# A change to a kernel

A Trainium2 kernel in Tile for eight cores. Each change is traced through the code before it is run; then its result is given, and at the end why.

## The inputs

The reference program's inputs, by name, type and shape, before any split over the cores:

~~~text
L0_attn_x: bfloat16 [8, 512, 128]
L0_ffn_gate_weight: bfloat16 [64, 128]
L0_ffn_e_bias: bfloat16 [64]
L0_ffn_w1: bfloat16 [64, 64, 128]
L0_ffn_w2: bfloat16 [64, 128, 64]
L0_ffn_w3: bfloat16 [64, 64, 128]
L0_ffn_shared_gate: bfloat16 [128, 128]
L0_ffn_shared_up: bfloat16 [128, 128]
L0_ffn_shared_down: bfloat16 [128, 128]
~~~

## The kernel

This version passes the check below.

~~~python
import ml_dtypes
import numpy as np
import concourse.bass as bass
from concourse import mybir
BF = mybir.dt.bfloat16
FP16 = mybir.dt.float16
F32 = mybir.dt.float32
ACT = mybir.ActivationFunctionType
ALU = mybir.AluOpType
AX = mybir.AxisListType
GROUPS = [list(range(8))]
def input_shard_spec():
    a = ("core_a", "core_b", "hbm")
    return {
        "L0_attn_x": (a, None, None),
        "L0_ffn_w1": (a, None, None),
        "L0_ffn_w2": (a, None, None),
        "L0_ffn_w3": (a, None, None),
    }
def kernel(tc, ins, outs):
    nc = tc.nc
    x, gate, ebias = ins["L0_attn_x"], ins["L0_ffn_gate_weight"], ins["L0_ffn_e_bias"]
    w1, w2, w3 = ins["L0_ffn_w1"], ins["L0_ffn_w2"], ins["L0_ffn_w3"]
    sg, su, sd = ins["L0_ffn_shared_gate"], ins["L0_ffn_shared_up"], ins["L0_ffn_shared_down"]
    out = outs[0]
    bf = ml_dtypes.bfloat16
    ident = np.eye(128, dtype=np.float32)
    p = np.arange(128)
    before = (p[:, None] < p[None, :]).astype(np.float32)
    cb_np = np.concatenate([before] * 3 + [before + ident] * 4, axis=1).astype(bf)
    tiny = np.broadcast_to(-(np.arange(64) + 1) * 1e-20, (128, 64)).astype(np.float32)
    hmask = (p[:, None] // 8 == np.arange(16)[None, :]).astype(np.float32)
    ca_np = np.concatenate([ident.astype(bf), hmask.view(bf), hmask.astype(bf)], axis=1)
    cf_np = np.concatenate([tiny, ident], axis=1).astype(np.float32)
    lt_np = -(np.arange(9)[None, :] < np.arange(8)[:, None]).astype(np.float32)
    lt_np[:, 8] = 128.5
    ca_d = nc.inline_tensor(ca_np, name="ca_tab")
    cb_d = nc.inline_tensor(cb_np, name="cb_tab")
    cf_d = nc.inline_tensor(cf_np, name="cf_tab")
    lt_d = nc.inline_tensor(lt_np, name="lt_tab")
    wk_d = nc.dram_tensor("wk_dram", [64, 512], BF)
    xh_d = nc.dram_tensor("xh_dram", [16, 512, 8], BF)
    from contextlib import ExitStack
    BANK = 2048
    with ExitStack() as es:
        cp = es.enter_context(tc.sbuf_pool(name="const", bufs=1))
        wp = es.enter_context(tc.sbuf_pool(name="work", bufs=2))
        fb = es.enter_context(tc.sbuf_pool(name="fb", bufs=1))
        pp = es.enter_context(tc.psum_pool(name="pp", bufs=1))
        def ptile(shape, dt, tag, bank, bufs=1):
            return pp.tile(shape, dt, name=tag, tag=tag, offset=bank * BANK, bufs=bufs)
        def rt(shape, dt=F32):
            return ptile(shape, dt, f"rt{flip[0]}", 7 - flip[0])
        flip = [0]
        nmh = cp.tile([128, 1], F32, name="nmh")
        nc.gpsimd.memset(nmh[:], -0.5)
        euler = cp.tile([128, 1], F32, name="euler")
        nc.gpsimd.memset(euler[:], float(np.e))
        zero = cp.tile([128, 512], BF, name="zero")
        nc.vector.memset(zero[:], 0.0)
        def warm(n, width=512):
            pz = ptile([128, 512], F32, "po", 6)
            for _ in range(n):
                nc.tensor.matmul(pz[:, 0:width], zero[:, 0:128], zero[:, 0:width], start=True, stop=True)
        ones = cp.tile([128, 1], BF, name="ones")
        nc.gpsimd.memset(ones[:], 1.0)
        mean_w = cp.tile([128, 1], BF, name="mean_w")
        nc.gpsimd.memset(mean_w[:], 1.0 / 512)
        xm = cp.tile([128, 4, 16, 128], BF, name="xm")
        nc.vector.memset(xm[:, 0, 8:16], 0.0)
        nc.vector.memset(xm[:, 1], 0.0)
        nc.gpsimd.memset(xm[:, 2:4], 0.0)
        warm(5)
        ca = cp.tile([128, 176], BF, name="ca")
        nc.scalar.dma_start(out=ca[:], in_=ca_d[:, :])
        x_sb = cp.tile([128, 4, 128], BF, name="x_sb")
        nc.sync.dma_start(out=x_sb[:], in_=x[0].rearrange("(p k) d -> p k d", k=4))
        cf = cp.tile([128, 192], F32, name="cf")
        nc.sync.dma_start(out=cf[:], in_=cf_d[:, :])
        idb = ca[:, 0:128]
        hmb = ca[:, 160:176]
        hm = ca[:, 128:160].bitcast(F32)
        tiny_t, idf = cf[:, 0:64], cf[:, 64:192]
        graw = cp.tile([64, 128], BF, name="graw")
        nc.sync.dma_start(out=graw[:], in_=gate[:, :])
        w13raw = cp.tile([128, 2, 4, 128], BF, name="w13raw")
        w2raw = cp.tile([128, 8, 64], BF, name="w2raw")
        nc.sync.dma_start(out=w13raw[:, 0], in_=w1.rearrange("e f h -> (e f) h").rearrange("(q p) h -> p q h", p=128))
        nc.sync.dma_start(out=w13raw[:, 1], in_=w3.rearrange("e f h -> (e f) h").rearrange("(q p) h -> p q h", p=128))
        nc.sync.dma_start(out=w2raw[:], in_=w2.rearrange("e h f -> h e f"))
        eb_b = cp.tile([128, 64], BF, name="eb_b")
        nc.sync.dma_start(out=eb_b[:], in_=ebias[:].unsqueeze(0).broadcast_to([128, 64]))
        sraw = cp.tile([128, 3, 128], BF, name="sraw")
        nc.sync.dma_start(out=sraw[:, 0], in_=sg[:, :])
        nc.sync.dma_start(out=sraw[:, 1], in_=su[:, :])
        nc.sync.dma_start(out=sraw[:, 2], in_=sd[:, :])
        cb = cp.tile([128, 896], BF, name="cb")
        nc.sync.dma_start(out=cb[:], in_=cb_d[:, 0:896])
        ust = cb[:, 0:896]
        pid = nc.sync.partition_id()
        lt = cp.tile([64, 9], F32, name="lt")
        nc.sync.dma_start(out=lt[:], in_=lt_d[bass.ds(pid, 1), :].broadcast_to([64, 9]))
        xT = cp.tile([128, 512], BF, name="xT")
        pts2 = [ptile([128, 256], BF, "tt", 4, 2) for _ in range(2)]
        for k in range(4):
            nc.tensor.transpose(pts2[k // 2][:, (k % 2) * 128 : (k % 2 + 1) * 128], x_sb[:, k], idb)
        pmu = rt([128, 1])
        for k in range(4):
            nc.tensor.matmul(pmu[:], x_sb[:, k], mean_w[:], start=(k == 0), stop=(k == 3))
        nc.vector.tensor_copy(xT[:, 0:256], pts2[0][:])
        nc.scalar.copy(xT[:, 256:512], pts2[1][:])
        wbc = cp.tile([128, 32, 512], BF, name="wbc")
        xsq = wbc[:, 31]
        nc.scalar.activation(xsq, xT[:], ACT.Square)
        def mask(eng, s, h):
            eng.tensor_scalar(xm[:, s, h], xT[:, s * 128 : (s + 1) * 128], hm[:, h : h + 1], None, ALU.mult)
        for h in list(range(8, 16)) + list(range(8)):
            s0 = 0 if h >= 8 else 1
            nc.sync.dma_start(
                out=xm[8 * h : 8 * h + 8, s0:4, h],
                in_=xT[8 * h : 8 * h + 8, s0 * 128 : 512].rearrange("p (s t) -> p s t", t=128),
            )
        for h in range(2):
            mask(nc.vector, 0, h)
        warm(2)
        musum = cp.tile([128, 1], F32, name="musum")
        muf = cp.tile([128, 16], F32, name="muf")
        mub = cp.tile([128, 2, 16], BF, name="mub")
        nc.vector.tensor_copy(musum[:], pmu[:])
        nc.vector.tensor_scalar(muf[:], hm, musum[:], None, ALU.mult)
        nc.vector.tensor_copy(mub[:, 0], muf[:])
        nc.vector.tensor_tensor(mub[:, 1], muf[:], mub[:, 0], ALU.subtract)
        mu2 = cp.tile([128, 16], BF, name="mu2")
        nc.gpsimd.tensor_tensor(mu2[:], mub[:, 0], mub[:, 0], ALU.mult)
        for h in range(2, 8):
            mask(nc.vector, 0, h)
        scr = wbc[:, 24:30].bitcast(F32).rearrange("p (c a) b -> p c (a b)", a=2)
        sco, prd, slow = scr[:, 0], scr[:, 1], scr[:, 2].rearrange("p (s d) -> p s d", s=4)
        bad = cp.tile([128, 64], BF, name="bad")
        badr = cp.tile([128, 1], BF, name="badr")
        c156 = cp.tile([128, 128], BF, name="c156")
        nc.gpsimd.memset(c156[:], 156.0)
        flag = cp.tile([128, 1], mybir.dt.int32, name="flag")
        nc.gpsimd.memset(slow, 0.0)
        mone = cp.tile([128, 1], F32, name="mone")
        nc.gpsimd.memset(mone[:], -1.0)
        def range_check(pnrm):
            for k in range(4):
                nc.tensor.matmul(pnrm[:, k], xsq[:, k * 128 : (k + 1) * 128], hmb, start=True, stop=False)
                nc.tensor.matmul(pnrm[:, k], c156[:], mu2[:], start=False, stop=True)
            nc.vector.tensor_scalar(bad[:], pnrm[:].rearrange("p k h -> p (k h)"), 75.0, 0.0, ALU.is_gt, ALU.add, accum_out=badr[:])
        def range_flag():
            pf = rt([128, 1])
            nc.tensor.matmul(pf[:], c156[:], badr[:], start=True, stop=True)
            nc.vector.tensor_copy(flag[:], pf[:])
        def slow_attention():
            rv = nc.gpsimd.value_load(flag[0:1, 0:1], min_val=0, max_val=156 * 128 * 64)
            with tc.If(rv > 0):
                g = nc.gpsimd
                kb = wbc[:, 0:8].rearrange("p a (b d) -> p (a b) d", d=8)
                kc = wbc[:, 8:24].bitcast(F32).rearrange("p (d a) b -> p d (a b)", a=2)
                def tree(v, n, op):
                    while n > 1:
                        n //= 2
                        if op == ALU.add:
                            g.tensor_tensor(v[..., 0:n], v[..., 0:n], v[..., n : 2 * n], ALU.add)
                        else:
                            g.tensor_tensor(v[..., 0:n], v[..., 0:n], v[..., n : 2 * n], ALU.subtract)
                            g.tensor_scalar(v[..., 0:n], v[..., 0:n], 0.0, None, ALU.max)
                            g.tensor_tensor(v[..., 0:n], v[..., 0:n], v[..., n : 2 * n], ALU.add)
                g.dma_start(out=xh_d.rearrange("h (k p) d -> p k h d", p=128)[:, 0], in_=x_sb[:, 0].rearrange("p (h d) -> p h d", d=8))
                for k in range(1, 4):
                    g.dma_start(out=xh_d.rearrange("h (k p) d -> p k h d", p=128)[:, k], in_=x_sb[:, k].rearrange("p (h d) -> p h d", d=8))
                for h in range(16):
                    g.dma_start(out=kb, in_=xh_d[h : h + 1].broadcast_to([128, 512, 8]))
                    km = fb.tile([128, 8], F32, name="km")
                    g.tensor_copy(kc, kb.rearrange("p k d -> p d k"))
                    tree(kc, 512, ALU.add)
                    g.tensor_scalar(km[:], kc[:, :, 0], 1.0 / 512, None, ALU.mult)
                    g.tensor_tensor(kc, kb.rearrange("p k d -> p d k"), km[:].unsqueeze(2).broadcast_to([128, 8, 512]), ALU.subtract)
                    q = fb.tile([128, 8], F32, name="q")
                    o8 = fb.tile([128, 8], F32, name="o8")
                    for s in range(4):
                        g.tensor_tensor(q[:], x_sb[:, s, h * 8 : h * 8 + 8], km[:], ALU.subtract)
                        g.tensor_scalar(sco, kc[:, 0], q[:, 0:1], None, ALU.mult)
                        for d in range(1, 8):
                            g.tensor_scalar(prd, kc[:, d], q[:, d : d + 1], None, ALU.mult)
                            g.tensor_tensor(sco, sco, prd, ALU.add)
                        g.tensor_copy(prd, sco)
                        tree(prd, 512, ALU.max)
                        g.tensor_scalar(sco, sco, prd[:, 0:1], -87.0, ALU.subtract, ALU.max)
                        g.tensor_tensor(sco, euler[:].broadcast_to([128, 512]), sco, ALU.pow)
                        for d in range(8):
                            g.tensor_tensor(prd, sco, kb[:, :, d], ALU.mult)
                            tree(prd, 512, ALU.add)
                            g.tensor_copy(o8[:, d : d + 1], prd[:, 0:1])
                        tree(sco, 512, ALU.add)
                        g.tensor_tensor(sco[:, 0:1], sco[:, 0:1], mone[:], ALU.pow)
                        g.tensor_scalar(slow[:, s, h * 8 : h * 8 + 8], o8[:], sco[:, 0:1], None, ALU.mult)
        V = cp.tile([128, 64, 9], FP16, name="V")
        ck = cp.tile([128, 64], F32, name="ck")
        PE = {mybir.EngineType.PE}
        def prep_values():
            pkey = rt([128, 4, 16])
            for k in range(4):
                for c in range(2):
                    nc.tensor.matmul(pkey[:, k], xT[:, k * 128 : (k + 1) * 128], mub[:, c], start=(c == 0), stop=(c == 1))
            pnrm = ptile([128, 4, 16], F32, "tt", 4, 2)
            nc.scalar.activation(ck[:], pkey[:].rearrange("p k h -> p (k h)"), ACT.Exp, scale=-1.0)
            nc.vector.tensor_copy(V[:, :, 8], ck[:])
            nc.vector.tensor_tensor(
                V[:, :, 0:8],
                x_sb[:].rearrange("p k (h d) -> p (k h) d", d=8),
                ck[:].unsqueeze(2).broadcast_to([128, 64, 8]),
                ALU.mult,
            )
            range_check(pnrm)
        wmine = cp.tile([128, 3, 512], BF, name="wmine")
        wall = cp.tile([128, 8, 3, 512], BF, name="wall")
        sT = cp.tile([128, 3, 128], BF, name="sT")
        gT = cp.tile([128, 64], F32, name="gT")
        ebp = cp.tile([128, 64], F32, name="ebp")
        def prep_weights():
            for m in range(3):
                ptw = rt([128, 512], BF)
                for q in range(4):
                    src = w13raw[:, m, q] if m < 2 else w2raw[:].rearrange("p e f -> p (e f)")[:, q * 128 : (q + 1) * 128]
                    nc.tensor.transpose(ptw[:, q * 128 : (q + 1) * 128], src, idb)
                    if q == 1:
                        yield
                nc.vector.tensor_copy(wmine[:, m], ptw[:])
                yield
            pts = rt([128, 512], BF)
            for m in range(3):
                nc.tensor.transpose(pts[:, m * 128 : (m + 1) * 128], sraw[:, m], idb)
            nc.tensor.transpose(pts[:, 384:448], graw[:], idb[0:64, 0:64])
            yield
            nc.vector.tensor_copy(sT[:], pts[:, 0:384].rearrange("p (a b) -> p a b", a=3))
            nc.vector.tensor_copy(gT[:], pts[:, 384:448])
            nc.vector.tensor_scalar(ebp[:], eb_b[:], 0.5, None, ALU.add)
            yield
            with tc.collective(replica_groups=GROUPS, shared_outs=[wall[:]], sems=1) as cc:
                (recv,) = cc.sems
                cc.remote_dma_broadcast_einops(
                    wall[:].rearrange("p r m f -> p r (m f)"),
                    wmine[:].rearrange("p m f -> p (m f)"),
                    remote_sem=recv,
                    repeat="R p f -> S p R f",
                )
                yield
                cc.wait_inc(recv, 16, acquire=[wall[:]])
            yield
        x1 = cp.tile([128, 4, 128], F32, name="x1")
        x1T = cp.tile([128, 512], BF, name="x1T")
        Msel = cp.tile([128, 4, 64], BF, name="Msel")
        wTs = cp.tile([64, 512], F32, name="wTs")
        estash = cp.tile([128, 6, 16, 128], BF, name="estash")
        stash_ix = {(1, 0): 0, (2, 0): 1, (3, 0): 2, (2, 1): 3, (3, 1): 4, (3, 2): 5}
        def ln_stats(src):
            st = wp.tile([128, 6], F32, name="st")
            nc.vector.bn_stats(st[:], src)
            return ln_rest(st)
        def ln_rest(st):
            mv = wp.tile([128, 2], F32, name="mv", bufs=3)
            nc.vector.bn_aggr(mv[:], st[:])
            ve = wp.tile([128, 1], F32, name="ve")
            rs = wp.tile([128, 1], F32, name="rs", bufs=3)
            nc.gpsimd.tensor_scalar(ve[:], mv[:, 1:2], 1.0, 1e-5, ALU.mult, ALU.add)
            nc.gpsimd.tensor_tensor(rs[:], ve[:], nmh[:], ALU.pow)
            return mv, rs
        def layernorm(dst, src):
            mv, rs = ln_stats(src)
            nc.vector.tensor_scalar(dst, src, mv[:, 0:1], rs[:], ALU.subtract, ALU.mult)
        units = [(s_, h0, nh) for s_, nh in ((0, 2), (1, 2), (2, 4), (3, 8)) for h0 in range(0, 16, nh)]
        def scores(s, h0, nh):
            nk = 4 - s
            w = nh * 128
            ps = ptile([128, 1024], F32, "S", 0, 2)
            for jj in range(nk):
                for c in range(0, w, 512):
                    c1 = min(w, c + 512)
                    nc.tensor.matmul(
                        ps[:, jj * w + c : jj * w + c1],
                        xT[:, (s + jj) * 128 : (s + jj + 1) * 128],
                        xm[:, s, h0 : h0 + nh].rearrange("p h t -> p (h t)")[:, c:c1],
                        start=True,
                        stop=True,
                    )
            es_t = wp.tile([128, 1024], BF, name="es_t", bufs=5)
            nc.scalar.activation(es_t[:, 0 : nk * w], ps[:, 0 : nk * w], ACT.Exp)
            return es_t
        def keep_transposed(s, h0, nh, es_t):
            nk = 4 - s
            if nk == 1:
                return
            ptt = ptile([128, nk - 1, nh, 128], BF, "tt", 4, 2)
            for jj in range(1, nk):
                for i in range(nh):
                    nc.tensor.transpose(ptt[:, jj - 1, i], es_t[:, (jj * nh + i) * 128 : (jj * nh + i + 1) * 128], idb)
            i0 = stash_ix[(s + 1, s)]
            nc.vector.tensor_copy(estash[:, i0 : i0 + nk - 1, h0 : h0 + nh], ptt[:])
        def pv(s, h0, nh, es_t, po):
            for i in range(nh):
                h = h0 + i
                for j in range(4):
                    lhs = (
                        es_t[:, ((j - s) * nh + i) * 128 : ((j - s) * nh + i + 1) * 128]
                        if j >= s
                        else estash[:, stash_ix[(s, j)], h]
                    )
                    nc.tensor.matmul(po[:, h], lhs, V[:, j * 16 + h], start=(j == 0), stop=(j == 3))
        def route(s, po):
            rc = wp.tile([128, 16], F32, name="rc")
            nc.vector.reciprocal(rc[:], po[:, :, 8])
            yield None
            att = wp.tile([128, 128], F32, name="att")
            nc.vector.tensor_tensor(
                att[:].rearrange("p (h d) -> p h d", d=8),
                po[:, :, 0:8],
                rc[:].unsqueeze(2).broadcast_to([128, 16, 8]),
                ALU.mult,
            )
            yield None
            nc.vector.copy_predicated(att[:], flag[:].broadcast_to([128, 128]), slow[:, s])
            yield None
            yield 0
            ys = wp.tile([128, 128], F32, name="ys", bufs=3)
            nc.vector.tensor_tensor(ys[:], att[:], x_sb[:, s], ALU.add)
            yield None
            st = wp.tile([128, 6], F32, name="st")
            nc.vector.bn_stats(st[:], ys[:])
            yield None
            mv, rs = ln_rest(st)
            yield 1
            nc.vector.tensor_scalar(x1[:, s], ys[:], mv[:, 0:1], rs[:], ALU.subtract, ALU.mult)
            yield None
            yield 2
            p1 = ptile([128, 128], F32, "U", 0, 4) if s == 1 else rt([128, 128])
            nc.tensor.transpose(p1[:], x1[:, s], idf)
            yield 3
            x1Tf = wp.tile([128, 128], F32, name="x1Tf")
            nc.scalar.copy(x1Tf[:], p1[:])
            nc.scalar.copy(x1T[:, s * 128 : (s + 1) * 128], p1[:])
            yield 4
            pl = ptile([128, 64], F32, "U", 0, 4) if s == 1 else rt([128, 64])
            nc.tensor.matmul(pl[:], x1Tf[:], gT[:], start=True, stop=True)
            th = wp.tile([128, 64], F32, name="th", bufs=4)
            nc.scalar.activation(th[:], pl[:], ACT.Tanh, scale=0.5)
            sc = wp.tile([128, 64], F32, name="sc", bufs=4)
            nc.gpsimd.tensor_scalar(sc[:], th[:], 0.5, 0.5, ALU.mult, ALU.add)
            yield 5
            sfc = wp.tile([128, 64], F32, name="sfc", bufs=3)
            nc.vector.scalar_tensor_tensor(sfc[:], th[:], 0.5, ebp[:], ALU.mult, ALU.add)
            yield None
            m8 = wp.tile([128, 8, 8], F32, name="m8")
            for gidx in range(8):
                nc.vector.max(m8[:, gidx], sfc[:, gidx * 8 : (gidx + 1) * 8])
                yield None
            gs = wp.tile([128, 8], F32, name="gs")
            nc.vector.tensor_tensor(gs[:], m8[:, :, 0], m8[:, :, 1], ALU.add)
            yield None
            gm = wp.tile([128, 8], F32, name="gm")
            nc.vector.max(gm[:], gs[:])
            yield None
            yield 6
            tmp = wp.tile([128, 64], F32, name="tmp", bufs=4)
            nc.vector.scalar_tensor_tensor(
                tmp[:].rearrange("p (a b) -> p a b", b=8),
                gs[:].unsqueeze(2).broadcast_to([128, 8, 8]),
                gm[:, 3:4],
                sfc[:].rearrange("p (a b) -> p a b", b=8),
                ALU.is_ge,
                ALU.mult,
            )
            yield None
            nc.vector.tensor_tensor(tmp[:], tmp[:], tiny_t, ALU.add)
            yield None
            t8 = wp.tile([128, 8], F32, name="t8", bufs=4)
            nc.vector.max(t8[:], tmp[:])
            yield None
            nc.vector.tensor_scalar(Msel[:, s], tmp[:], t8[:, 7:8], None, ALU.is_ge)
            yield None
            yield 7
            wu = wp.tile([128, 64], F32, name="wu", bufs=4)
            den = wp.tile([128, 1], F32, name="den", bufs=4)
            nc.vector.scalar_tensor_tensor(wu[:], tmp[:], t8[:, 7:8], sc[:], ALU.is_ge, ALU.mult, accum_out=den[:])
            yield None
            nc.vector.tensor_scalar(den[:], den[:], 1e-20, 0.4, ALU.add, ALU.mult)
            yield None
            nc.vector.reciprocal(den[:], den[:])
            yield None
            (nc.gpsimd if s == 0 else nc.vector).tensor_scalar(wu[:], wu[:], den[:], None, ALU.mult)
            yield 8
            pw = rt([64, 128])
            nc.tensor.transpose(pw[:], wu[:], idf)
            yield 9
            nc.scalar.copy(wTs[:, s * 128 : (s + 1) * 128], pw[:])
            yield 10
        def run(b, stage):
            flip[0] = 1 if b == 3 else 0 if b == 2 else flip[0]
            while done[b] < stage:
                got = next(R[b])
                if got is not None:
                    done[b] = got
        def chase(first, second):
            while done[first[0]] < first[1]:
                for b, stage in (first, second):
                    if done[b] < stage:
                        flip[0] = 1 if b == 3 else 0 if b == 2 else flip[0]
                        got = next(R[b])
                        if got is not None:
                            done[b] = got
        done = {}
        prs = cp.tile([128, 17, 2, 512], BF, name="prs")
        def wtile(j, m):
            return sT[:, m] if j == 32 else wall[:, j // 4, m, (j % 4) * 128 : (j % 4 + 1) * 128]
        ffn_units = [(q, t) for t in range(2) for q in range(17)]
        gu = {}
        def ffn_mm(k, fill=0):
            q, t = ffn_units[k]
            tok = slice(256 * t, 256 * t + 256)
            n = 2 if q < 16 else 1
            pair = []
            for m in range(2):
                pm = ptile([128, 2, 256], F32, "G", 4, 2) if m == 0 else ptile([128, 2, 256], F32, "U", 0, 4) if k < 26 else ptile([128, 2, 256], F32, "UL", 0, 3)
                for _ in range(fill):
                    nc.tensor.matmul(pm[:].rearrange("p a b -> p (a b)"), zero[:, 0:128], zero[:], start=True, stop=True)
                for i in range(n):
                    nc.tensor.matmul(pm[:, i], wtile(2 * q + i, m), x1T[:, tok], start=True, stop=True)
                pair.append(pm)
            gu[k] = pair
        halves = {}
        def ffn_act(k, kind):
            n = 2 if ffn_units[k][0] < 16 else 1
            pg, pu = gu.pop(k)
            sl = wp.tile([128, 2, 256], BF, name="sl", bufs=8)
            nc.scalar.activation(sl[:, 0:n], pg[:, 0:n], ACT.Silu)
            if kind != "D":
                ub = wp.tile([128, 2, 256], BF, name="ub", bufs=6)
                nc.scalar.copy(ub[:, 0:n], pu[:, 0:n])
                pu = ub
            halves[k] = sl, pu, kind
        def ffn_mul(k):
            q, t = ffn_units[k]
            n = 2 if q < 16 else 1
            sl, pu, kind = halves.pop(k)
            (nc.gpsimd if kind == "P" else nc.vector).tensor_tensor(
                prs[:, q, 0:n, 256 * t : 256 * t + 256], pu[:, 0:n], sl[:, 0:n], ALU.mult
            )
        warm_act = cp.tile([128, 1], F32, name="warm_act")
        pws = prep_weights()
        R = {}
        plan = {
            8: [(0, 0)], 9: [(0, 1)], 10: [(0, 2)], 11: [(0, 4)], 12: [(0, 5)], 13: [(0, 6)], 14: [(0, 7)], 15: [(0, 8)],
            16: [(1, 0)], 17: [(1, 1)], 18: [(1, 2), (0, 10)],
        }
        mixed = {mybir.EngineType.PE, mybir.EngineType.Activation, mybir.EngineType.DVE, mybir.EngineType.Pool}
        with tc.manual_schedule(engines=mixed):
            ets = {0: scores(*units[0])}
            ets[1] = scores(*units[1])
            prep_values()
            po = {}
            for n in range(21):
                if n == 5:
                    slow_attention()
                if n + 2 < len(units):
                    ets[n + 2] = scores(*units[n + 2])
                if n < len(units):
                    keep_transposed(*units[n], ets[n])
                if n > 0:
                    u = units[n - 1]
                    if u[1] == 0:
                        flip[0] = u[0] % 2
                        po[u[0]] = ptile([128, 16, 9], F32, f"po{flip[0]}", 6 + flip[0])
                    pv(*u, ets.pop(n - 1), po[u[0]])
                    if n == 1:
                        range_flag()
                    for _ in range({2: 1, 3: 1, 4: 1, 5: 1, 6: 1, 7: 1, 8: 2, 9: 1, 20: 1}.get(n, 0)):
                        next(pws)
                    if units[n][0] != u[0]:
                        R[u[0]], done[u[0]] = route(u[0], po[u[0]]), -1
                for b, stage in plan.get(n, []):
                    run(b, stage)
            def mm(*ks):
                for k in ks:
                    ffn_mm(k)
            flip[0] = 1
            po[3] = ptile([128, 16, 9], F32, "po1", 7)
            R[3], done[3] = route(3, po[3]), -1
            pv(*units[20], ets.pop(20), po[3])
            run(1, 3)
            nc.scalar.activation(warm_act[:], nmh[:], ACT.Silu)
            run(1, 4)
            pv(*units[21], ets.pop(21), po[3])
            run(1, 5)
            mm(0)
            run(2, 1)
            A, M = ffn_act, ffn_mul
            chase((3, 0), (1, 7))
            run(2, 2)
            chase((3, 1), (1, 7))
            mm(1)
            A(0, "P")
            M(0)
            mm(2)
            A(1, "P")
            run(2, 4)
            mm(3)
            A(2, "P")
            run(1, 7)
            M(1)
            run(3, 2)
            run(2, 5)
            mm(4)
            A(3, "P")
            run(3, 4)
            M(2)
            mm(5)
            run(1, 8)
            run(2, 6)
            A(4, "P")
            M(3)
            run(3, 5)
            mm(6)
            A(5, "P")
            M(4)
            flip[0] = 0
            run(1, 10)
            mm(7)
            A(6, "P")
            M(5)
            chase((3, 7), (2, 7))
            mm(8)
            A(7, "P")
            M(6)
            flip[0] = 0
            pc = ptile([64, 512], F32, "po", 6)
            def cumsum(s):
                nc.tensor.matmul(pc[:], Msel[:, s], ust[:, 384 - 128 * s : 896 - 128 * s], start=(s == 0), stop=(s == 3))
            for s in range(2):
                cumsum(s)
            mm(9)
            A(8, "D")
            mm(10)
            A(9, "D")
            pn = rt([64, 1])
            for s in range(4):
                nc.tensor.matmul(pn[:], Msel[:, s], ones[:], start=(s == 0), stop=(s == 3))
            cmine = cp.tile([64, 1], F32, name="cmine")
            nc.vector.tensor_copy(cmine[:], pn[:])
            call = cp.tile([64, 9, 1], F32, name="call")
            nc.gpsimd.memset(call[:, 8], 1.0)
            with tc.collective(replica_groups=GROUPS, shared_outs=[call[:, 0:8]], sems=1) as cc:
                (recv,) = cc.sems
                cc.remote_dma_broadcast_einops(call[:, 0:8], cmine[:], remote_sem=recv, repeat="R p f -> S p R f")
                M(7)
                run(2, 8)
                run(3, 8)
                cumsum(2)
                cumsum(3)
                flip[0] = 0
                run(2, 10)
                mm(11)
                A(10, "D")
                M(8)
                flip[0] = 0
                for _ in range(2):
                    next(R[3])
                M(9)
                mm(12)
                A(11, "D")
                M(10)
                cc.wait_inc(recv, 16, acquire=[call[:, 0:8]])
            cl = cp.tile([64, 9], F32, name="cl")
            thr = cp.tile([64, 1], F32, name="thr")
            nc.vector.scalar_tensor_tensor(
                cl[:], call[:].rearrange("p r f -> p (r f)"), 1.0, lt[:], ALU.mult, ALU.mult, accum_out=thr[:]
            )
            wk = cp.tile([64, 512], BF, name="wk")
            nc.vector.scalar_tensor_tensor(wk[:], pc[:], thr[:], wTs[:], ALU.is_le, ALU.mult)
            nc.sync.dma_start(out=wk_d[:, :], in_=wk[:])
            for t in range(2):
                for q0, q1 in ((0, 3), (3, 8), (8, 16)):
                    for h in range(2):
                        nc.sync.dma_start(
                            out=wbc[64 * h : 64 * h + 64, 2 * q0 : 2 * q1, 256 * t : 256 * t + 256],
                            in_=wk_d[4 * q0 : 4 * q1, 256 * t : 256 * t + 256]
                            .rearrange("(j e) t -> e j t", e=2)[h]
                            .unsqueeze(0)
                            .broadcast_to([64, 2 * (q1 - q0), 256]),
                        )
            fin = cp.tile([128, 4, 128], BF, name="fin")
            every = cp.tile([128, 2, 8, 2, 128], BF, name="every")
            def weigh(q, t, pool):
                tok = slice(256 * t, 256 * t + 256)
                (nc.gpsimd if pool else nc.vector).tensor_tensor(
                    prs[:, q, :, tok], prs[:, q, :, tok], wbc[:, 2 * q : 2 * q + 2, tok], ALU.mult
                )
            def open_acc(blocks, bank):
                acc = ptile([128, len(blocks), 128], F32, f"pacc{bank}", bank)
                for n, b in enumerate(blocks):
                    nc.tensor.matmul(acc[:, n], idf, x1[:, b], start=(n == 0), stop=False, skip_group_check=True)
                return acc
            def ffn_out(q, t, blocks, acc, last=False):
                for i in range(2 if q < 16 else 1):
                    for n, s in enumerate(blocks):
                        lhs = prs[:, q, i, 256 * t + s * 128 : 256 * t + (s + 1) * 128]
                        nc.tensor.matmul(acc[:, n], lhs, wtile(2 * q + i, 2), start=False, stop=last, skip_group_check=True)
            def finish(acc, blocks, on_act):
                k = len(blocks)
                mv2 = wp.tile([128, 2, 2], F32, name="mv2")
                st2 = wp.tile([128, 2, 6], F32, name="st2")
                for i in range(k):
                    nc.vector.bn_stats(st2[:, i], acc[:, i])
                for i in range(k):
                    nc.vector.bn_aggr(mv2[:, i], st2[:, i])
                rs2 = wp.tile([128, 2], F32, name="rs2")
                if on_act:
                    nc.scalar.activation(rs2[:, 0:k], mv2[:, 0:k, 1], ACT.Sqrt, bias=eps[:])
                    nc.vector.reciprocal(rs2[:, 0:k], rs2[:, 0:k])
                else:
                    nc.gpsimd.tensor_scalar(rs2[:, 0:k], mv2[:, 0:k, 1], 1.0, 1e-5, ALU.mult, ALU.add)
                    nc.gpsimd.tensor_tensor(rs2[:, 0:k], rs2[:, 0:k], nmh[:].broadcast_to([128, k]), ALU.pow)
                return acc, blocks, mv2, rs2
            def normalise(part):
                acc, blocks, mv2, rs2 = part
                for i, b in enumerate(blocks):
                    nc.vector.tensor_scalar(fin[:, b], acc[:, i], mv2[:, i, 0:1], rs2[:, i : i + 1], ALU.subtract, ALU.mult)
            def send(cc, b0, n, sem):
                cc.remote_dma_broadcast_einops(
                    every[:, b0 // 2, :, b0 % 2 : b0 % 2 + n].rearrange("p r b d -> p r (b d)"),
                    fin[:, b0 : b0 + n].rearrange("p b d -> p (b d)"),
                    remote_sem=sem,
                    repeat="R p f -> S p R f",
                )
            def store(t):
                nc.sync.dma_start(
                    out=out.rearrange("r (p k) d -> p r k d", k=4)[:, :, 2 * t : 2 * t + 2], in_=every[:, t]
                )
            eps = cp.tile([128, 1], F32, name="eps")
            nc.gpsimd.memset(eps[:], 1e-5)
            jobs = [(q, t) for t in range(2) for q in range(16)]
            accs = {}
            made = [0]
            spent = {0: 0, 3: 0}
            def job(pool):
                if made[0] < 32:
                    weigh(*jobs[made[0]], pool)
                    made[0] += 1
            def outs(upto, upto3):
                while spent[0] < min(upto, 32):
                    q, t = jobs[spent[0]]
                    if q == 0 and t == 0:
                        accs[0] = open_acc((0, 1), 7)
                        ffn_out(16, 0, (0, 1), accs[0])
                    elif q == 0:
                        accs[2] = open_acc((2,), 6)
                        accs[3] = open_acc((3,), 3)
                    ffn_out(q, t, (0, 1) if t == 0 else (0,), accs[2 * t], t == 0 and q == 15)
                    spent[0] += 1
                while spent[3] < min(upto3, spent[0]):
                    q, t = jobs[spent[3]]
                    if t == 1:
                        ffn_out(q, 1, (1,), accs[3])
                    spent[3] += 1
            M(11)
            start = 23
            part = None
            wait = 0
            with ExitStack() as late:
                for k in range(12, 34):
                    u = k - start
                    if k + 1 < 34:
                        mm(k + 1)
                    A(k, ("DDDDDPDDDDD" + "CCCCCCCCCCC")[k - 12])
                    M(k)
                    if u >= 0:
                        if u % 4 != 3:
                            job(True)
                        job(False)
                        if u % 3 != 2:
                            job(False)
                        outs(made[0] - 4, made[0] - 4)
                    if part is not None and wait == 0:
                        normalise(part)
                        cc = late.enter_context(tc.collective(replica_groups=GROUPS, shared_outs=[every[:, 0]], sems=1))
                        send(cc, 0, 2, cc.sems[0])
                        part, wait = None, -1
                    if wait > 0:
                        wait -= 1
                    if part is None and wait == 0 and spent[0] >= 16:
                        part, wait = finish(accs[0], (0, 1), False), 2
                if part is not None:
                    normalise(part)
                    cc = late.enter_context(tc.collective(replica_groups=GROUPS, shared_outs=[every[:, 0]], sems=1))
                    send(cc, 0, 2, cc.sems[0])
                nc.scalar.activation(warm_act[:], eps[:], ACT.Sqrt)
                while made[0] < 32:
                    job(False)
                outs(32, 26)
                ffn_out(16, 1, (0,), accs[2], True)
                outs(32, 32)
                ffn_out(16, 1, (1,), accs[3], True)
                cc.wait_inc(cc.sems[0], 16, acquire=[every[:, 0]])
            store(0)
            p2 = finish(accs[2], (2,), True)
            normalise(p2)
            with tc.collective(replica_groups=GROUPS, shared_outs=[every[:, 1]], sems=1) as cc:
                send(cc, 2, 1, cc.sems[0])
                p3 = finish(accs[3], (3,), True)
                normalise(p3)
                send(cc, 3, 1, cc.sems[0])
                cc.wait_inc(cc.sems[0], 32, acquire=[every[:, 1]])
            store(1)
~~~

## The check

Each version is built for the chip and then run in the instruction-level simulator with its race detector on. The run must end, and the outputs must be finite and agree with the reference within bounds. A version can fail by a data race, a semaphore race, a deadlock, NaN or inf, wrong values, a read of memory that it has not written, or a refusal by the build. The simulator fills memory that was never written with NaN and refuses most reads of bytes that still belong to an earlier tile. Tile gives a tile its slot at its first write; tiles of one tag take their slots in the order in which the code first writes them, while other ready work may be reordered; a deadlock over slots is found when the kernel is built. The race detector takes semaphore waits and drains, with what follows from them, as order. Queue order serves between TensorE's matmuls and transposes, except in the row-tile case below; on another engine it does not order a compute instruction's write after an earlier compute instruction's read, whatever the distance. It also counts as data races, when nothing orders them, two engines on one PSUM bank and 32-partition quadrant, reads included; two matmuls from different row tiles of one tiling mode into one bank and quadrant; and two Pool instructions in which different Q7 cores both read or both write the same 16 partitions, the cores being counted from each operand's start partition. A wait on an engine's compute instruction covers its earlier compute instructions. Most reads of SBUF or PSUM bytes last written under another tensor's name are refused, padding included.

## Change 1, to the kernel above

~~~diff
--- before.py
+++ after.py
@@ -299,8 +299,8 @@
                     nc.tensor.transpose(ptt[:, jj - 1, i], es_t[:, (jj * nh + i) * 128 : (jj * nh + i + 1) * 128], idb)
             i0 = stash_ix[(s + 1, s)]
             nc.vector.tensor_copy(estash[:, i0 : i0 + nk - 1, h0 : h0 + nh], ptt[:])
-        def pv(s, h0, nh, es_t, po):
-            for i in range(nh):
+        def pv(s, h0, nh, es_t, po, i0=0, i1=None):
+            for i in range(i0, i1 or nh):
                 h = h0 + i
                 for j in range(4):
                     lhs = (
@@ -322,7 +322,6 @@
             )
             yield None
             nc.vector.copy_predicated(att[:], flag[:].broadcast_to([128, 128]), slow[:, s])
-            yield None
             yield 0
             ys = wp.tile([128, 128], F32, name="ys", bufs=3)
             nc.vector.tensor_tensor(ys[:], att[:], x_sb[:, s], ALU.add)
@@ -333,7 +332,6 @@
             mv, rs = ln_rest(st)
             yield 1
             nc.vector.tensor_scalar(x1[:, s], ys[:], mv[:, 0:1], rs[:], ALU.subtract, ALU.mult)
-            yield None
             yield 2
             p1 = ptile([128, 128], F32, "U", 0, 4) if s == 1 else rt([128, 128])
             nc.tensor.transpose(p1[:], x1[:, s], idf)
@@ -361,7 +359,6 @@
             yield None
             gm = wp.tile([128, 8], F32, name="gm")
             nc.vector.max(gm[:], gs[:])
-            yield None
             yield 6
             tmp = wp.tile([128, 64], F32, name="tmp", bufs=4)
             nc.vector.scalar_tensor_tensor(
@@ -379,7 +376,6 @@
             nc.vector.max(t8[:], tmp[:])
             yield None
             nc.vector.tensor_scalar(Msel[:, s], tmp[:], t8[:, 7:8], None, ALU.is_ge)
-            yield None
             yield 7
             wu = wp.tile([128, 64], F32, name="wu", bufs=4)
             den = wp.tile([128, 1], F32, name="den", bufs=4)
@@ -402,14 +398,12 @@
                 got = next(R[b])
                 if got is not None:
                     done[b] = got
-        def chase(first, second):
-            while done[first[0]] < first[1]:
-                for b, stage in (first, second):
-                    if done[b] < stage:
-                        flip[0] = 1 if b == 3 else 0 if b == 2 else flip[0]
-                        got = next(R[b])
-                        if got is not None:
-                            done[b] = got
+        def seq(order):
+            for b in map(int, order.replace(" ", "")):
+                flip[0] = 1 if b == 3 else 0
+                got = next(R[b])
+                if got is not None:
+                    done[b] = got
         done = {}
         prs = cp.tile([128, 17, 2, 512], BF, name="prs")
         def wtile(j, m):
@@ -430,16 +424,22 @@
                 pair.append(pm)
             gu[k] = pair
         halves = {}
-        def ffn_act(k, kind):
+        def ffn_silu(k):
             n = 2 if ffn_units[k][0] < 16 else 1
-            pg, pu = gu.pop(k)
             sl = wp.tile([128, 2, 256], BF, name="sl", bufs=8)
-            nc.scalar.activation(sl[:, 0:n], pg[:, 0:n], ACT.Silu)
+            nc.scalar.activation(sl[:, 0:n], gu[k][0][:, 0:n], ACT.Silu)
+            halves[k] = sl
+        def ffn_up(k, kind):
+            n = 2 if ffn_units[k][0] < 16 else 1
+            pu = gu.pop(k)[1]
             if kind != "D":
                 ub = wp.tile([128, 2, 256], BF, name="ub", bufs=6)
                 nc.scalar.copy(ub[:, 0:n], pu[:, 0:n])
                 pu = ub
-            halves[k] = sl, pu, kind
+            halves[k] = halves[k], pu, kind
+        def ffn_act(k, kind):
+            ffn_silu(k)
+            ffn_up(k, kind)
         def ffn_mul(k):
             q, t = ffn_units[k]
             n = 2 if q < 16 else 1
@@ -487,63 +487,52 @@
             flip[0] = 1
             po[3] = ptile([128, 16, 9], F32, "po1", 7)
             R[3], done[3] = route(3, po[3]), -1
-            pv(*units[20], ets.pop(20), po[3])
-            run(1, 3)
+            A, M = ffn_act, ffn_mul
+            pv(*units[20], ets[20], po[3], 0, 3)
+            seq("1")
+            pv(*units[20], ets.pop(20), po[3], 3)
+            seq("11")
             nc.scalar.activation(warm_act[:], nmh[:], ACT.Silu)
-            run(1, 4)
             pv(*units[21], ets.pop(21), po[3])
-            run(1, 5)
-            mm(0)
-            run(2, 1)
-            A, M = ffn_act, ffn_mul
-            chase((3, 0), (1, 7))
-            run(2, 2)
-            chase((3, 1), (1, 7))
-            mm(1)
+            seq("2222 1 2121 3131313")
+            mm(0, 1)
             A(0, "P")
+            ffn_silu(1)
+            seq("2 313 111111")
+            mm(2)
+            seq("2")
+            mm(3)
+            seq("2")
+            ffn_up(1, "P")
+            seq("2")
+            ffn_silu(2)
+            seq("3 121")
+            seq("3")
+            seq("3")
+            ffn_up(2, "P")
             M(0)
-            mm(2)
-            A(1, "P")
-            run(2, 4)
-            mm(3)
-            A(2, "P")
-            run(1, 7)
+            seq("3")
+            mm(4)
             M(1)
-            run(3, 2)
-            run(2, 5)
-            mm(4)
             A(3, "P")
-            run(3, 4)
+            mm(5)
             M(2)
-            mm(5)
-            run(1, 8)
-            run(2, 6)
             A(4, "P")
-            M(3)
-            run(3, 5)
-            mm(6)
-            A(5, "P")
-            M(4)
-            flip[0] = 0
-            run(1, 10)
-            mm(7)
-            A(6, "P")
-            M(5)
-            chase((3, 7), (2, 7))
-            mm(8)
-            A(7, "P")
-            M(6)
-            flip[0] = 0
+            seq("22222222 22 3 2323323323 33")
             pc = ptile([64, 512], F32, "po", 6)
             def cumsum(s):
                 nc.tensor.matmul(pc[:], Msel[:, s], ust[:, 384 - 128 * s : 896 - 128 * s], start=(s == 0), stop=(s == 3))
-            for s in range(2):
-                cumsum(s)
-            mm(9)
-            A(8, "D")
-            mm(10)
-            A(9, "D")
-            pn = rt([64, 1])
+            cumsum(0)
+            cumsum(1)
+            mm(6)
+            M(3)
+            A(5, "P")
+            cumsum(2)
+            mm(7)
+            M(4)
+            A(6, "D")
+            seq("31313131 33")
+            pn = ptile([64, 1], F32, "rt0", 7)
             for s in range(4):
                 nc.tensor.matmul(pn[:], Msel[:, s], ones[:], start=(s == 0), stop=(s == 3))
             cmine = cp.tile([64, 1], F32, name="cmine")
@@ -553,23 +542,30 @@
             with tc.collective(replica_groups=GROUPS, shared_outs=[call[:, 0:8]], sems=1) as cc:
                 (recv,) = cc.sems
                 cc.remote_dma_broadcast_einops(call[:, 0:8], cmine[:], remote_sem=recv, repeat="R p f -> S p R f")
+                cumsum(3)
+                M(5)
+                M(6)
+                mm(8)
+                A(7, "D")
+                seq("1")
+                seq("23232323")
+                seq("1")
                 M(7)
-                run(2, 8)
-                run(3, 8)
-                cumsum(2)
-                cumsum(3)
-                flip[0] = 0
-                run(2, 10)
+                mm(9)
+                A(8, "P")
+                M(8)
+                seq("2")
+                mm(10)
+                A(9, "D")
+                seq("2")
+                M(9)
+                seq("3")
                 mm(11)
                 A(10, "D")
-                M(8)
-                flip[0] = 0
-                for _ in range(2):
-                    next(R[3])
-                M(9)
+                seq("3")
+                M(10)
                 mm(12)
-                A(11, "D")
-                M(10)
+                A(11, "P")
                 cc.wait_inc(recv, 16, acquire=[call[:, 0:8]])
             cl = cp.tile([64, 9], F32, name="cl")
             thr = cp.tile([64, 1], F32, name="thr")
@@ -664,7 +660,7 @@
                         ffn_out(q, 1, (1,), accs[3])
                     spent[3] += 1
             M(11)
-            start = 23
+            start = 20
             part = None
             wait = 0
             with ExitStack() as late:
@@ -672,7 +668,7 @@
                     u = k - start
                     if k + 1 < 34:
                         mm(k + 1)
-                    A(k, ("DDDDDPDDDDD" + "CCCCCCCCCCC")[k - 12])
+                    A(k, ("DDPDDDPD" + "CCDCCDCCDCCDCC")[k - 12])
                     M(k)
                     if u >= 0:
                         if u % 4 != 3:
~~~

### Trace

1. Hunks in order.
 - `pv` gains `i0`, `i1`, so one unit's heads may be split (po tile, `V`, `estash`).
 - Four `yield None` lines go from `route`, leaving 31 resumptions that do work.
 - `chase` becomes `seq`, which sets `flip[0] = 1 if b == 3 else 0` before each `next(R[b])`. `flip` picks tag and bank in `rt`: 0 gives `rt0` in bank 7, 1 gives `rt1` in bank 6.
 - `ffn_act` splits into `ffn_silu` (tag sl, tag G) and `ffn_up` (tag ub, tags U/UL).
 - The middle section is reissued: `mm`, `A`, `M`, routes 1 to 3, `cumsum` (bank 6), `pn` (now explicitly `rt0`, bank 7).
 - The body of the counts collective is reordered; the lines `flip[0] = 0` before the last steps of routes 2 and 3 are gone.
 - `start` goes from 23 to 20, and the kind string changes.

2. `pv` split. The first call has i0=0, i1=3, giving heads 0 to 2 of unit 20; the second has i0=3 and `i1 or nh` = 8, giving heads 3 to 7. `ets[20]` is read first and popped by the second call. All eight heads are written once, with each head's start and stop inside one call. This closes.

3. Route steps after the removals, numbered by `next`: 1 rc, 2 att, 3 copy_predicated (0), 4 ys, 5 bn_stats, 6 ln_rest (1), 7 x1 (2), 8 p1 (3), 9 copies (4), 10 pl/tanh/sc (5), 11 sfc, 12 to 19 maxes, 20 gs, 21 gm (6), 22 tmp, 23 add, 24 t8, 25 Msel (7), 26 wu, 27 and 28 den, 29 wu scaled (8), 30 `pw = rt([64, 128])` plus transpose (9), 31 wTs copy (10). The plan takes route 0 to step 31 and route 1 to step 7 by n = 18.

4. First strings. "1" gives route 1 step 8 and "11" gives 9 and 10. "2222 1 2121 3131313" takes route 2 to 6, route 1 to 16 and route 3 to 4. x1T blocks 0 and 1 therefore have their writers before `mm(0, 1)`. "2 313 111111" takes route 2 to 7, route 3 to 6 and route 1 to 23.

5. Does route 2's step 8, using `rt0` in bank 7, meet po[3], also bank 7? Route 3 steps 1 and 2 read po[3] and were issued in step 4's string, so bank 7 can be released. Route 3's step 8 takes `rt1`, bank 6; po[2] there was read by route 2 steps 1 and 2. Each route's pl follows its p1 copies on the same tag. No cycle here.

6. Do the U and G rings hold? U is taken by p1, pl, then mm 0, 1, 2, and so on. mm(2) needs p1, read at step 9; mm(3) needs pl, read by tanh; mm(4) needs mm 0, read in `ffn_up(0)`. mm(10) needs mm 6, kind "D", read by `M(6)` before `mm(8)`. mm(11) needs mm 7, also "D", read by `M(7)` before `mm(9)`. mm(13) needs mm 9, read by `M(9)` before `mm(11)`. For G, mm(2) needs silu 0 and mm(3) needs silu 1, both already issued. The rings progress.

7. Next strings. "2", "2", "2" take route 2 to 10. "3 121" takes route 3 to 7, route 1 to 25 and route 2 to 11. Three single "3" take route 3 to 10. "22222222 22 3 2323323323 33" takes route 2 to 21 and then to 25, and route 3 to 11, then six more (17), then 19. `Msel` blocks 0, 1 and 2 thus exist before `cumsum(0)`, `cumsum(1)` and `cumsum(2)`. "31313131 33" takes route 3 to 25 and route 1 to 29, so `Msel` block 3 exists before the `pn` loop and `cumsum(3)`.

8. What else sits in bank 6 while `pc` lives? `pc = ptile([64, 512], F32, "po", 6)` is first written by `cumsum(0)` and last read by `nc.vector.scalar_tensor_tensor(wk[:], pc[:], thr[:], wTs[:], ALU.is_le, ALU.mult)`, after the collective. Its 512 fp32 fill the whole 2 KiB bank. Any `rt` with flip 1 between those two lines claims the same bank.
 - `pn` names "rt0" and bank 7, so it is clear.
 - Route 1 step 30 comes from `seq("1")`: flip 0, bank 7, clear once `cmine` has read `pn`.
 - "23232323" takes routes 2 and 3 from 25 to 29, DVE work with no PSUM tile.
 - Route 2 step 30 comes from `seq("2")`: flip 0, bank 7. Step 31 follows.

9. Route 3 step 30 comes from the first `seq("3")` after `M(9)`. Recounting route 3: 4 + 2 + 1 + 1 + 1 + 1 = 10, then 1 + 6 + 2 = 19, then 4 + 2 = 25, then 4 = 29. This call is number 30, hence `pw`. `seq` sets flip to 1 for b == 3, so `rt([64, 128])` is tag `rt1` at bank 6, on top of live `pc`. The old code reset the flag here: `flip[0] = 0`, then `for _ in range(2): next(R[3])`.

10. Follow the consequence. The transpose into `pw` needs bank 6, which `pc` releases only after the `wk` instruction reads it. `wk` reads all of `wTs`, whose columns 384 to 511 are written by route 3 step 31, `nc.scalar.copy(wTs[:, s * 128 : (s + 1) * 128], pw[:])`, which waits for that transpose. So the transpose waits for `wk`, `wk` for the copy, the copy for the transpose. Nor can another ordering free it: the dependences alone close the ring. Were the slot granted without waiting, the later read of `pc` would meet bytes taken over by `rt1`, a different failure; but overlapping offsets already rely on release elsewhere (po0 and rt1 in bank 6, S and U in banks 0 to 3).

11. Remaining places. The kind string has 8 + 14 = 22 entries for k = 12 to 33. With start 20, `made` runs 3, 6, 8, 10, 13, 15, 18, 20, 22 for u = 0 to 8. `accs[3]` in bank 3 opens at k = 28, when mm(29) already uses UL in banks 0 to 2 and the U tiles up to k = 25 have been consumed. Job 31 runs at k = 32 (u = 12), after `M(32)` wrote unit (15, 1). These close.

12. Weighing. One fault is certain on every schedule: route 3's `pw` goes to bank 6 while `pc` holds it, and the release of `pc` depends on `pw`. The build looks for slot deadlocks, so this should be met before any simulation. The lesser possibility is an overwritten `pc` refused at its read. The forecast is a deadlock.

Verdict before the run: it deadlocks (chance of passing: 3 in 100).

### Result

The version deadlocked.

~~~text
concourse.bass_interp.DeadlockException: Deadlock detected!
Tile rt1_10716 (needed by I-10717, InstMatmult from kernel.py::391) is waiting for a slot of tag 'rt1' (without tag= or offset=, a tile's tag is its name) of pool 'pp' (bufs=1); live tiles on the bytes of that tag's free slots: po_10614.
If tiles on the same bytes must be live at the same time, give one of them other bytes, for example with offset= or a larger ring window.
Core 0, ins I-10719, InstMatmult from kernel.py::423 deadlocked waiting for instruction I-10717, InstMatmult from kernel.py::391 to start in instruction I-10719
Core 0, ins I-10720, InstMatmult from kernel.py::423 deadlocked waiting for instruction I-10719, InstMatmult from kernel.py::423 to start in instruction I-10720
Core 0, ins I-10722, InstMatmult from kernel.py::423 deadlocked waiting for instruction I-10720, InstMatmult from kernel.py::423 to start in instruction I-10722
Core 0, ins I-10726, InstTensorCopy from kernel.py::393 deadlocked waiting for instruction I-10717, InstMatmult from kernel.py::391 to complete in instruction I-10726
Core 0, ins I-10732, InstMatmult from kernel.py::423 deadlocked waiting for instruction I-10730
~~~

## Trying a fix

Steps 9 and 10 found it: `rt1_10716` is route 3's `pw`, first written by I-10717 at line 391; `po_10614` is `pc`; I-10726 at line 393 is the copy into `wTs`. Resumption 30 must run with `flip[0]` at 0, in bank 7; resumption 31 allocates nothing.

~~~diff
--- before.py
+++ after.py
@@ -560,5 +560,6 @@
                 seq("2")
                 M(9)
-                seq("3")
+                flip[0] = 0
+                next(R[3])
                 mm(11)
                 A(10, "D")
~~~

Route 3's `pw` becomes `rt0` in bank 7. Its earlier user there, route 2's `pw`, is read by resumption 31 before `M(9)`, so the slot frees without `wk`. `done[3]` is not read again, and no later `rt` call meets the flag. The U, G and UL rings recount as closed. The risk left is a second fault in the reordered middle section or in the earlier `start`, which the build stop hid. Chance of passing: 87 in 100.

The patched version passed the check.

The pass confirms that route 3's `pw` in bank 7 closes no other cycle; it did not test that pair of lines against other cures, and the patched version was not run on a chip. The patch cures the fault and keeps the reordering. It gives up a separate bank: `pw` now waits for route 2's copy. "must run with `flip[0]` at 0" is too strong: naming the tile "rt0" in bank 7, as `pn` does, would also serve.

## Why change 1 failed

The rule that decides the case is that a tile waits for its slot until live tiles on the same bytes are released; it comes from the message. `pc` is live from `cumsum(0)` until `wk` reads it. Before the change, `flip[0] = 0` followed by direct `next(R[3])` calls kept route 3's last PSUM tile off that bank.

On a chip. The build stops while the instructions are being ordered, so no program exists and nothing reaches a chip.

The trace in hindsight. The forecast of the trace was right. Step 9 decided it, by counting route 3 to its 30th step; step 10 closed the cycle through `wTs` and `wk`. One clause of step 10 claims too much: the dependences alone do not close the ring, since it also needs `cumsum(0)` to have opened `pc` before the transpose; with the transpose and its copy first, bank 6 would have been free again for `pc`. Tile cannot choose that order for this code, because it keeps the first writes of overlapping tiles placed by offset in program order, so step 12's "on every schedule" holds. The counts that decide agree on a recount: route 3 stands at 4, 6, 7, 10, 11, 17, 19, 25 and 29 before the fatal call, and the job counts in step 11 run 3, 6, 8, 10, 13, 15, 18, 20, 22 as stated. Step 10 left open whether the slot might be granted over live bytes; the message settles that it waits. The closed checks of steps 6 and 11 are borne out only by the patched version's pass, which keeps those lines.

To carry over. When a reordering replaces hand-set bank selectors with a rule by caller, recount each later step that allocates PSUM and check whether the bank it now gets is held by a live tile with a reader that depends on that step.
